# A change to a kernel

A Trainium2 kernel in Tile for eight cores. Each change is traced through the code before it is run; then its result is given, and at the end why.

## The inputs

From the reference program:

~~~python
kernel_name = 'mk_early_fusion_d1_tok_img1024_r4_d7e3c1'
~~~

The reference program's inputs, by name, type and shape, before any split over the cores:

~~~text
x: bfloat16 [32, 3, 96, 96]
txt: bfloat16 [32, 77, 256]
L0_tok_W_lin: bfloat16 [256, 768]
L0_tok_b_lin: bfloat16 [256]
L0_tok_class_token: bfloat16 [1, 1, 256]
L0_tok_position_embeddings: bfloat16 [1, 37, 256]
L0_attn_Wq: bfloat16 [256, 256]
L0_attn_Wk: bfloat16 [256, 256]
L0_attn_Wv: bfloat16 [256, 256]
L0_attn_Wo: bfloat16 [256, 256]
L0_ffn_gate_w: bfloat16 [8, 256]
L0_ffn_expert_w: bfloat16 [8, 256, 256]
~~~

## The kernel

This version passes the check below.

~~~python
import numpy as np
import ml_dtypes
import concourse.bass as bass
import concourse.tile as tile
from concourse import mybir
from concourse.libnrt import PhysicalAddress, get_dma_mask_from_physical, logical_to_physical_core_id
BF = mybir.dt.bfloat16
F32 = mybir.dt.float32
ALU = mybir.AluOpType
AF = mybir.ActivationFunctionType
AX = mybir.AxisListType
ALL = ("core_a", "core_b", "hbm")
def input_shard_spec():
    return {
        "x": (ALL, None, None, None),
        "txt": (ALL, None, None),
        "L0_ffn_expert_w": (ALL, None, None),
    }
def _consts():
    ident = np.eye(128, dtype=np.float32)
    s39 = np.zeros((128, 128), np.float32)
    stx = np.zeros((128, 2, 128), np.float32)
    for i in range(2):
        for p in range(37):
            s39[p, i * 64 + p] = 1
        s39[37, i * 64 + 1 : i * 64 + 37] = 1
        s39[38, i * 64] = 1
    for i in range(2):
        for s in range(27):
            stx[s, i, i * 64 + 37 + s] = 1
    ones2 = np.zeros((128, 2), np.float32)
    ones2[:64, 0] = 1
    ones2[64:, 1] = 1
    mf = np.zeros((128, 4), np.float32)
    for p in range(128):
        mf[p, 1 + 2 * ((p // 16) % 2)] = 1
    return np.concatenate([ident, s39, stx.reshape(128, 256), ones2, mf], 1)
def kernel(tc, ins, outs):
    nc = tc.nc
    x, txt = ins["x"], ins["txt"]
    wl, bl = ins["L0_tok_W_lin"], ins["L0_tok_b_lin"]
    cls, pos = ins["L0_tok_class_token"], ins["L0_tok_position_embeddings"]
    wq, wk, wv, wo = (ins["L0_attn_W" + n] for n in "qkvo")
    gw, ew = ins["L0_ffn_gate_w"], ins["L0_ffn_expert_w"]
    out = outs[0]
    cb_np = _consts()
    NCB = cb_np.shape[1]
    cb_d = nc.inline_tensor(cb_np.astype(ml_dtypes.bfloat16))
    PE, DV, AC, PO, SP = nc.tensor, nc.vector, nc.scalar, nc.gpsimd, nc.sync
    EPS = 1e-5
    PT_ = PhysicalAddress
    with tc.sbuf_pool(name="sb", bufs=1) as sb, \
         tc.sbuf_pool(name="sm", bufs=4) as sm, \
         tc.sbuf_pool(name="ym", bufs=6) as ymp, \
         tc.psum_pool(name="ph", bufs=1) as ph, \
         tc.psum_pool(name="pw", bufs=5) as pw:
        lab = [sb.tile([128, 8, 256], BF, name=f"lab{t}") for t in range(2)]
        lcd = sb.tile([100, 8, 2, 256], BF, name="lcd")
        eT = sb.tile([128, 8, 512], BF, name="eT")
        with tc.collective(replica_groups=[list(range(8))],
                           shared_outs=[lab[0][:], lab[1][:], lcd[:], eT[:]], sems=4) as cc:
            s_e, s_cd, s_a, s_b = cc.sems
            xt = sb.tile([128, 4, 64, 16], BF, name="xt")
            xt32 = xt[:].bitcast(F32)
            wl_s = sb.tile([128, 2, 2, 1024], BF, name="wl_s")
            wl32 = wl_s[:].bitcast(F32)
            DV.memset(wl32[:, :, :, 384:512], 0.0)
            DV.memset(xt32[:, :, 0:1, :], 0.0)
            DV.memset(xt32[:, :, 37:64, :], 0.0)
            DV.memset(xt32[32:64, :, 1:37, :], 0.0)
            cb = sb.tile([128, NCB], BF, name="cb")
            AC.dma_start(cb[:], cb_d[:, :])
            SP.dma_start(wl_s[:, :, 0, 0:768], wl.rearrange("(t p) f -> p t f", p=128))
            mh = sb.tile([128, 1], F32, name="mh")
            for c in range(3):
                eng = (SP, AC, PO)[c]
                for b in range(4):
                    eng.dma_start(
                        xt[c * 16 : c * 16 + 16, b, 1:37, :].rearrange("p (a w) x -> p a (w x)", a=6),
                        x[b, c].rearrange("(a y) w -> y a w", y=16))
            PO.memset(mh[:], -0.5)
            ew_s = sb.tile([128, 2, 256], BF, name="ew_s")
            SP.dma_start(ew_s[:], ew[0].rearrange("(t p) c -> p t c", p=128))
            tb = sb.tile([100, 2, 256], BF, name="tb")
            for i in range(2):
                SP.dma_start(tb[50 * i : 50 * i + 50], txt.rearrange("(t i) s d -> i s t d", i=2)[i, 27:77])
            gs = sb.tile([8, 256], BF, name="gs")
            PO.dma_start(gs[:], gw[:, :])
            ta = sb.tile([27, 4, 256], BF, name="ta")
            PO.dma_start(ta[:], txt[:, 0:27, :].rearrange("b s d -> s b d"))
            pb = sb.tile([39, 256], BF, name="pb")
            AC.dma_start(pb[0:37, :], pos[0])
            SP.dma_start(pb[37:38, :], bl.rearrange("(o d) -> o d", o=1))
            AC.dma_start(pb[38:39, :], cls[0])
            wsb = {}
            for n, w_ in (("k", wk), ("q", wq), ("v", wv), ("o", wo)):
                wsb[n] = sb.tile([128, 2, 256], BF, name="w" + n)
                SP.dma_start(wsb[n][:], w_.rearrange("(t p) e -> p t e", p=128))
            ident = cb[:, 0:128]
            ones2 = cb[:, 512:514]
            mf = cb[:, 514:518].bitcast(F32)
            vb = sb.tile([128, 2, 2, 8, 34], BF, name="vb")
            PO.memset(vb[:], 0.0)
            PO.tensor_copy(vb[:, :, :, :, 32:34].rearrange("p t i j o -> p (t i j) o"),
                           ones2.unsqueeze(1).to_broadcast([128, 32, 2]))
            idf = sb.tile([128, 128], F32, name="idf")
            PO.tensor_copy(idf[:], ident)
            wT = sb.tile([128, 8, 2, 128], BF, name="wT")
            for t in range(2):
                DV.tensor_copy(wl_s[:, t, 1, 0:760], wl_s[:, t, 0, 8:768])
            wl_v = wl_s[:].rearrange("p t h (f x) -> p t (h f) x", x=16)
            for g in range(4):
                tp = pw.tile([128, 2, 2, 128], BF, name="tp", tag="w")
                for j in range(2):
                    for t in range(2):
                        PE.transpose(tp[:, j, t, :], wl_v[:, t, :, 2 * g + j], ident)
                (AC.copy if g % 2 else DV.tensor_copy)(wT[:, 2 * g : 2 * g + 2], tp[:])
            for b in range(4):
                DV.tensor_copy(xt[64:128, b, 1:37, 0:8], xt[0:64, b, 1:37, 8:16])
            H = [ph.tile([128, 256], F32, name=f"H{t}") for t in range(2)]
            for t in range(2):
                for j in range(8):
                    PE.matmul(H[t][:], xt[:, 2 * t : 2 * t + 2, :, j].rearrange("p i s -> p (i s)"),
                              wT[:, j].rearrange("p t d -> p (t d)"), start=(j == 0), stop=False, skip_group_check=True)
                for i in range(2):
                    PE.matmul(H[t][:], cb[0:27, 256 + 128 * i : 384 + 128 * i], ta[:, 2 * t + i, :], start=False, stop=False, skip_group_check=True)
                PE.matmul(H[t][:], cb[0:39, 128:256], pb[:], start=False, stop=True, skip_group_check=True)
            gT = sb.tile([128, 2, 8], F32, name="gT")
            tg = pw.tile([128, 2, 8], BF, name="tg", tag="w")
            for c in range(2):
                PE.transpose(tg[:, c, :], gs[:, c * 128 : c * 128 + 128], ident[:8, :8])
            DV.tensor_copy(gT[:], tg[:])
            eo = sb.tile([128, 2, 2, 128], BF, name="eo")
            tpe = pw.tile([128, 2, 2, 128], BF, name="tpe", tag="w")
            for c in range(2):
                for t in range(2):
                    PE.transpose(tpe[:, c, t, :], ew_s[:, t, c * 128 : c * 128 + 128], ident)
            AC.mul(eo[:], tpe[:], 0.5)
            inc = cc.remote_dma_broadcast_einops(eT[:], eo[:].rearrange("p c t d -> p (c t d)"),
                                                 remote_sem=s_e, repeat="R p f -> S p R f")
            cc.wait_inc(s_e, inc, acquire=[eT[:]])
            def stats(src, T):
                st = sm.tile([128, 6], F32, name="st")
                mv = sm.tile([128, 2], F32, name="mv")
                rs = sm.tile([128, 1], F32, name="rs")
                DV.bn_stats(st[:T], src)
                DV.bn_aggr(mv[:T], st[:T])
                ve = sm.tile([128, 1], F32, name="ve")
                PO.tensor_scalar(ve[:T], mv[:T, 1:2], EPS, None, ALU.add)
                PO.tensor_tensor(rs[:T], ve[:T], mh[:T], ALU.pow)
                return mv, rs
            km = sb.tile([128, 2, 2, 2, 2, 64], BF, name="km")
            qs = sb.tile([128, 2, 2, 128], BF, name="qs")
            for t in range(2):
                mv, rs = stats(H[t][:], 128)
                xh = sm.tile([128, 256], BF, name="xh")
                DV.tensor_scalar(xh[:], H[t][:], mv[:, 0:1], rs[:], ALU.subtract, ALU.mult)
                tpx = pw.tile([128, 2, 128], BF, name="tpx", tag="w")
                for c in range(2):
                    PE.transpose(tpx[:, c, :], xh[:, c * 128 : c * 128 + 128], ident)
                xD = sb.tile([128, 2, 128], BF, name=f"xD{t}")
                AC.copy(xD[:], tpx[:])
                kp = pw.tile([128, 2, 128], F32, name="kp", tag="w")
                qp = pw.tile([128, 2, 128], F32, name="qp", tag="w")
                vp = pw.tile([128, 2, 8, 16], F32, name="vp", tag="w")
                for n, dst in (("k", kp), ("q", qp)):
                    for e in range(2):
                        for c in range(2):
                            PE.matmul(dst[:, e, :], wsb[n][:, c, e * 128 : e * 128 + 128], xD[:, c, :],
                                      start=(c == 0), stop=(c == 1), skip_group_check=True)
                kv = kp[:].rearrange("p e (i k) -> p e i k", i=2)
                DV.tensor_scalar(km[:, t, :, :, 0, :], kv, mf[:, 0:1], None, ALU.mult)
                AC.activation(km[:, t, :, :, 1, :], kv, AF.Copy, scale=mf[:, 1:2])
                AC.copy(qs[:, t], qp[:])
                for o in range(2):
                    for i in range(2):
                        for c in range(2):
                            PE.matmul(vp[64 * o : 64 * o + 64, i], xD[:, c, 64 * i : 64 * i + 64],
                                      wsb["v"][:, c, :].rearrange("p (j o d) -> p o j d", o=2, d=16)[:, o],
                                      start=(c == 0 and i == 0), stop=(c == 1 and i == 1), skip_group_check=True)
                for o in range(2):
                    (DV.tensor_copy, AC.copy)[o](
                        vb[64 * o : 64 * o + 64, t, :, :, 16 * o : 16 * o + 16].rearrange("p i j d -> p (i j) d"),
                        vp[64 * o : 64 * o + 64].rearrange("p i j d -> p (i j) d"))
            Pt = sb.tile([128, 4, 4, 128], BF, name="Pt")
            S = []
            for r in range(4):
                S.append(pw.tile([128, 2, 2, 2, 64], F32, name="S", tag="w"))
            for t in range(2):
                for e in range(2):
                    for r in range(4):
                        for i in range(2):
                            rows = slice(32 * r, 32 * r + 32)
                            PE.matmul(S[r][64 * i : 64 * i + 64, t, e],
                                      qs[rows, t, e, 64 * i : 64 * i + 64],
                                      km[rows, t, e, i].rearrange("p o k -> p (o k)"),
                                      start=(t == 0 and e == 0), stop=False, skip_group_check=True)
            for r in range(4):
                nm = sm.tile([128, 8], BF, name="nm")
                sv = S[r][:].rearrange("p t e o k -> p (t e o) k")
                with nc.allow_low_precision(reason="row max rounded to bf16"):
                    DV.tensor_reduce(nm[:], sv, axis=AX.X, op=ALU.max, negate=True)
                PE.matmul(sv, ident, nm[:].unsqueeze(2).to_broadcast([128, 8, 64]), start=False, stop=True, skip_group_check=True)
                pr = sm.tile([128, 4, 128], BF, name="pr")
                AC.activation(pr[:].rearrange("p a b -> p (a b)"), S[r][:].rearrange("p t e o k -> p (t e o k)"), AF.Exp, scale=0.25)
                tp = pw.tile([128, 4, 128], BF, name="tpp", tag="w")
                for a in range(4):
                    PE.transpose(tp[:, a, :], pr[:, a, :], ident)
                (DV.tensor_copy if r < 2 else AC.copy)(Pt[:, r], tp[:])
            for t in range(2):
                cp = pw.tile([128, 2, 4, 34], F32, name="cp", tag="w")
                for e in range(2):
                    for r in range(4):
                        for i in range(2):
                            PE.matmul(cp[64 * i : 64 * i + 64, e, r, :], Pt[:, r, 2 * t + e, 64 * i : 64 * i + 64],
                                      vb[:, t, i, 4 * e + r, :], start=(e == 0 and r == 0), stop=True, skip_group_check=True)
                rd = sm.tile([128, 8, 2], F32, name="rd")
                cv = cp[:].rearrange("p e r d -> p (e r) d")
                DV.reciprocal(rd[:], cv[:, :, 32:34])
                cn = sm.tile([128, 256], BF, name="cn")
                DV.tensor_tensor(cn[:].rearrange("p (j o d) -> p j o d", j=8, o=2),
                                 cv[:, :, 0:32].rearrange("p j (o d) -> p j o d", o=2),
                                 rd[:].unsqueeze(3).to_broadcast([128, 8, 2, 16]), ALU.mult)
                tpc = pw.tile([128, 2, 128], BF, name="tpc", tag="w")
                for c in range(2):
                    PE.transpose(tpc[:, c, :], cn[:, c * 128 : c * 128 + 128], ident)
                cT = sb.tile([128, 2, 128], BF, name=f"cT{t}")
                AC.copy(cT[:], tpc[:])
                for e in range(2):
                    PE.matmul(H[t][:], cT[:, e, :], wsb["o"][:, e, :], start=False, stop=(e == 1), skip_group_check=True)
            def moe(src, T, acc, nm, dst):
                mv, rs = stats(src, T)
                nrs = sm.tile([128, 1], F32, name="nrs")
                PO.tensor_scalar(nrs[:T], rs[:T], -0.5, None, ALU.mult)
                hc = sm.tile([128, 256], F32, name="hc")
                DV.tensor_scalar(hc[:T], src, mv[:T, 0:1], None, ALU.subtract)
                tpx = pw.tile([128, 2, 128], F32, name="tpm", tag="w")
                for c in range(2):
                    PE.transpose(tpx[:, c, :T], hc[:T, c * 128 : c * 128 + 128], idf[:T, :T])
                xT = sm.tile([128, 2, 128], BF, name="xT")
                xTf = sm.tile([128, 2, 128], F32, name="xTf")
                DV.tensor_copy(xTf[:, :, :T], tpx[:, :, :T])
                AC.copy(xT[:, :, :T], tpx[:, :, :T])
                lg = pw.tile([128, 8], F32, name="lg", tag="w")
                for c in range(2):
                    PE.matmul(lg[:T], xTf[:, c, :T], gT[:, c, :], start=(c == 0), stop=(c == 1))
                top = sm.tile([128, 8], F32, name="top")
                DV.max(top[:T], lg[:T])
                nt = sm.tile([128, 1], F32, name="nt")
                DV.tensor_scalar(nt[:T], top[:T, 0:1], top[:T, 1:2], nrs[:T], ALU.add, ALU.mult)
                th = sm.tile([128, 8], F32, name="th")
                AC.activation(th[:T], lg[:T], AF.Tanh, bias=nt[:T], scale=rs[:T])
                mk = sm.tile([128, 8], F32, name="mk")
                DV.tensor_scalar(mk[:T], lg[:T], top[:T, 1:2], rs[:T], ALU.is_ge, ALU.mult)
                we = sm.tile([128, 8], F32, name="we")
                DV.scalar_tensor_tensor(we[:T], th[:T], 1.0, mk[:T], ALU.add, ALU.mult)
                for q in range(4):
                    ep = pw.tile([128, 2, 256], F32, name="ep", tag="w")
                    for c in range(2):
                        PE.matmul(ep[:T], xT[:, c, :T], eT[:, 2 * q : 2 * q + 2, 256 * c : 256 * c + 256],
                                  start=(c == 0), stop=(c == 1))
                    ye = ymp.tile([128, 2, 256], BF, name="ye")
                    if q % 2 == 0:
                        DV.tensor_tensor(ye[:T], ep[:T], we[:T, 2 * q : 2 * q + 2].unsqueeze(2).to_broadcast([T, 2, 256]), ALU.mult)
                    else:
                        for a in range(2):
                            w1 = we[:T, 2 * q + a : 2 * q + a + 1]
                            if q == 3 and a == 0:
                                DV.tensor_scalar(ye[:T, a, :], ep[:T, a, :], w1, None, ALU.mult)
                            else:
                                AC.activation(ye[:T, a, :], ep[:T, a, :], AF.Copy, scale=w1)
                    for a in range(2):
                        PE.matmul(acc[:T], ident[:T, :T], ye[:T, a, :], start=False, stop=(q == 3 and a == 1), skip_group_check=True)
                DV.tensor_copy(dst, acc[:T])
            for t in range(2):
                acc = ph.tile([128, 256], F32, name="acc", tag="acc")
                PE.matmul(acc[:100], ident[:100, :100], tb[:, t, :], start=True, stop=False, skip_group_check=True)
                moe(tb[:, t, :], 100, acc, f"c{t}", lcd[:, 0, t, :])
            for t in range(2):
                moe(H[t][:], 128, H[t], f"b{t}", lab[t][:, 0, :])
            o5 = out.rearrange("(r t i) s d -> t i s r d", t=2, i=2)
            o4 = out.rearrange("(r i) s d -> i s r d", i=2)
            PA = {}
            def arms(engines, rank0, others):
                for arm in tc.SwitchCoreId(engines):
                    lg_ = arm.logical
                    rank = lg_ % 8
                    base = lg_ - rank
                    phys = [logical_to_physical_core_id(base % 128 + k, arm.node_id_4, trn_type="TRN2") for k in range(8)]
                    assert phys[rank] == arm.pa.phys
                    if rank == 0:
                        tot = sum(bin(get_dma_mask_from_physical(phys[k], phys[0])).count("1") for k in range(1, 8))
                        rank0(tot)
                    else:
                        tgt = PT_.from_phys(phys[0], node_id=arm.node_id_4)
                        mask = get_dma_mask_from_physical(phys[rank], phys[0])
                        others(rank, dict(pid=tgt.pnc, routing_id=tgt.rid, dma_engine_mask=mask))
            def r0_cd(tot):
                cc.wait_entry_barrier(synchronizes=[lcd[:]])
                cc.wait_inc(s_cd, tot, acquire=[lcd[:]])
                for i in range(2):
                    SP.dma_start(o4[i, 64:114], lcd[50 * i : 50 * i + 50].rearrange("p r t d -> p (r t) d"))
            def rk_cd(rank, kw):
                cc.remote_dma(lcd[:, rank].rearrange("p t d -> p (t d)"), lcd[:, 0].rearrange("p t d -> p (t d)"), remote_sem=s_cd, **kw)
            def r0_ab(tot):
                for t, s_ in ((0, s_a), (1, s_b)):
                    cc.wait_inc(s_, tot, acquire=[lab[t][:]])
                    for i in range(2):
                        SP.dma_start(o5[t, i, 0:64], lab[t][64 * i : 64 * i + 64])
            def rk_ab(rank, kw):
                for t, s_ in ((0, s_a), (1, s_b)):
                    cc.remote_dma(lab[t][:, rank], lab[t][:, 0], remote_sem=s_, **kw)
            ENG = [mybir.EngineType.Pool, mybir.EngineType.SP]
            arms(ENG, r0_cd, rk_cd)
            arms(ENG, r0_ab, rk_ab)
~~~

## The check

Each version is built for the chip and then run in the instruction-level simulator with its race detector on. The run must end, and the outputs must be finite and agree with the reference within bounds. A version can fail by a data race, a semaphore race, a deadlock, NaN or inf, wrong values, a read of memory that it has not written, or a refusal by the build. The simulator fills memory that was never written with NaN and refuses most reads of bytes that still belong to an earlier tile. Tile gives a tile its slot at its first write; tiles of one tag take their slots in the order in which the code first writes them, while other ready work may be reordered; a deadlock over slots is found when the kernel is built. The race detector takes semaphore waits and drains, with what follows from them, as order. Queue order serves between TensorE's matmuls and transposes, except in the row-tile case below; on another engine it does not order a compute instruction's write after an earlier compute instruction's read, whatever the distance. It also counts as data races, when nothing orders them, two engines on one PSUM bank and 32-partition quadrant, reads included; two matmuls from different row tiles of one tiling mode into one bank and quadrant; and two Pool instructions in which different Q7 cores both read or both write the same 16 partitions, the cores being counted from each operand's start partition. A wait on an engine's compute instruction covers its earlier compute instructions. Most reads of SBUF or PSUM bytes last written under another tensor's name are refused, padding included.

## Change 1, to the kernel above

~~~diff
--- before.py
+++ after.py
@@ -53,7 +53,7 @@
          tc.sbuf_pool(name="sm", bufs=4) as sm, \
          tc.sbuf_pool(name="ym", bufs=6) as ymp, \
          tc.psum_pool(name="ph", bufs=1) as ph, \
-         tc.psum_pool(name="pw", bufs=5) as pw:
+         tc.psum_pool(name="pw", bufs=6) as pw:
         lab = [sb.tile([128, 8, 256], BF, name=f"lab{t}") for t in range(2)]
         lcd = sb.tile([100, 8, 2, 256], BF, name="lcd")
         eT = sb.tile([128, 8, 512], BF, name="eT")
@@ -62,222 +62,356 @@
             s_e, s_cd, s_a, s_b = cc.sems
             xt = sb.tile([128, 4, 64, 16], BF, name="xt")
             xt32 = xt[:].bitcast(F32)
-            wl_s = sb.tile([128, 2, 2, 1024], BF, name="wl_s")
-            wl32 = wl_s[:].bitcast(F32)
-            DV.memset(wl32[:, :, :, 384:512], 0.0)
-            DV.memset(xt32[:, :, 0:1, :], 0.0)
-            DV.memset(xt32[:, :, 37:64, :], 0.0)
-            DV.memset(xt32[32:64, :, 1:37, :], 0.0)
+            wl_s = [sb.tile([128, 2, 64, 16], BF, name=f"wl{t}") for t in range(2)]
+            zz = sb.tile([128, 512], BF, name="zz")
+            dm = sb.tile([128, 1], F32, name="dm")
+            mh = sb.tile([128, 1], F32, name="mh")
             cb = sb.tile([128, NCB], BF, name="cb")
-            AC.dma_start(cb[:], cb_d[:, :])
-            SP.dma_start(wl_s[:, :, 0, 0:768], wl.rearrange("(t p) f -> p t f", p=128))
-            mh = sb.tile([128, 1], F32, name="mh")
-            for c in range(3):
-                eng = (SP, AC, PO)[c]
-                for b in range(4):
-                    eng.dma_start(
-                        xt[c * 16 : c * 16 + 16, b, 1:37, :].rearrange("p (a w) x -> p a (w x)", a=6),
-                        x[b, c].rearrange("(a y) w -> y a w", y=16))
-            PO.memset(mh[:], -0.5)
             ew_s = sb.tile([128, 2, 256], BF, name="ew_s")
-            SP.dma_start(ew_s[:], ew[0].rearrange("(t p) c -> p t c", p=128))
             tb = sb.tile([100, 2, 256], BF, name="tb")
-            for i in range(2):
-                SP.dma_start(tb[50 * i : 50 * i + 50], txt.rearrange("(t i) s d -> i s t d", i=2)[i, 27:77])
             gs = sb.tile([8, 256], BF, name="gs")
-            PO.dma_start(gs[:], gw[:, :])
             ta = sb.tile([27, 4, 256], BF, name="ta")
-            PO.dma_start(ta[:], txt[:, 0:27, :].rearrange("b s d -> s b d"))
             pb = sb.tile([39, 256], BF, name="pb")
-            AC.dma_start(pb[0:37, :], pos[0])
-            SP.dma_start(pb[37:38, :], bl.rearrange("(o d) -> o d", o=1))
-            AC.dma_start(pb[38:39, :], cls[0])
-            wsb = {}
-            for n, w_ in (("k", wk), ("q", wq), ("v", wv), ("o", wo)):
-                wsb[n] = sb.tile([128, 2, 256], BF, name="w" + n)
-                SP.dma_start(wsb[n][:], w_.rearrange("(t p) e -> p t e", p=128))
+            wsb = {n: sb.tile([128, 2, 256], BF, name="w" + n) for n in "kqvo"}
+            vb = sb.tile([128, 2, 2, 8, 34], BF, name="vb")
+            wT = sb.tile([128, 8, 2, 128], BF, name="wT")
+            gT = sb.tile([128, 2, 8], BF, name="gT")
+            eo = sb.tile([128, 2, 2, 128], BF, name="eo")
+            km = sb.tile([128, 2, 2, 2, 2, 64], BF, name="km")
+            qs = sb.tile([128, 2, 2, 128], BF, name="qs")
+            xD = [sb.tile([128, 2, 128], BF, name=f"xD{t}") for t in range(2)]
+            cT = [sb.tile([128, 2, 128], BF, name=f"cT{t}") for t in range(2)]
+            Pt = sb.tile([128, 4, 4, 128], BF, name="Pt")
+            H = [ph.tile([128, 256], F32, name=f"H{t}") for t in range(2)]
             ident = cb[:, 0:128]
             ones2 = cb[:, 512:514]
             mf = cb[:, 514:518].bitcast(F32)
-            vb = sb.tile([128, 2, 2, 8, 34], BF, name="vb")
-            PO.memset(vb[:], 0.0)
-            PO.tensor_copy(vb[:, :, :, :, 32:34].rearrange("p t i j o -> p (t i j) o"),
-                           ones2.unsqueeze(1).to_broadcast([128, 32, 2]))
-            idf = sb.tile([128, 128], F32, name="idf")
-            PO.tensor_copy(idf[:], ident)
-            wT = sb.tile([128, 8, 2, 128], BF, name="wT")
-            for t in range(2):
-                DV.tensor_copy(wl_s[:, t, 1, 0:760], wl_s[:, t, 0, 8:768])
-            wl_v = wl_s[:].rearrange("p t h (f x) -> p t (h f) x", x=16)
-            for g in range(4):
-                tp = pw.tile([128, 2, 2, 128], BF, name="tp", tag="w")
-                for j in range(2):
+            def wtile(shape, dt, name):
+                return pw.tile(shape, dt, name=name, tag="w")
+            def ldx(eng, c, b):
+                eng.dma_start(
+                    xt[c * 16 : c * 16 + 16, b, 1:37, :].rearrange("p (a w) x -> p a (w x)", a=6),
+                    x[b, c].rearrange("(a y) w -> y a w", y=16))
+            with tc.manual_schedule():
+                DV.memset(zz[:].bitcast(F32), 0.0)
+                DV.memset(dm[:], 0.0)
+                DV.memset(xt32[32:64, :, 1:37, 0:4], 0.0)
+                for t in range(2):
+                    for h in range(2):
+                        DV.memset(wl_s[t][:].bitcast(F32)[:, h, 48:64, 0:4], 0.0)
+                for b in range(4):
+                    DV.memset(xt32[:, b, 0:1, 0:4], 0.0)
+                    DV.memset(xt32[:, b, 37:64, 0:4], 0.0)
+                for t in range(2):
+                    SP.dma_start(wl_s[t][:, 0, 0:48, :].rearrange("p f x -> p (f x)"), wl[t * 128 : t * 128 + 128, :])
+                AC.dma_start(cb[:], cb_d[:, :])
+                AC.dma_start(ew_s[:], ew[0].rearrange("(t p) c -> p t c", p=128))
+                for b in range(4):
+                    ldx(SP, 0, b)
+                for b in range(4):
+                    ldx(PO, 1, b)
+                ldx(AC, 2, 0)
+                ldx(AC, 2, 1)
+                ldx(PO, 2, 2)
+                ldx(PO, 2, 3)
+                for i in range(2):
+                    SP.dma_start(tb[50 * i : 50 * i + 50], txt.rearrange("(t i) s d -> i s t d", i=2)[i, 27:77])
+                SP.dma_start(gs[:], gw[:, :])
+                AC.dma_start(pb[0:37, :], pos[0])
+                SP.dma_start(ta[:], txt[:, 0:27, :].rearrange("b s d -> s b d"))
+                SP.dma_start(pb[37:38, :], bl.rearrange("(o d) -> o d", o=1))
+                SP.dma_start(pb[38:39, :], cls[0])
+                for n, w_ in (("k", wk), ("q", wq), ("v", wv), ("o", wo)):
+                    SP.dma_start(wsb[n][:], w_.rearrange("(t p) e -> p t e", p=128))
+                PO.memset(mh[:], -0.5)
+                PO.memset(vb[:], 0.0)
+                PO.tensor_copy(vb[:, :, :, :, 32:34].rearrange("p t i j o -> p (t i j) o"),
+                               ones2.unsqueeze(1).to_broadcast([128, 32, 2]))
+                warm = wtile([128, 512], F32, "warm")
+                for k in range(7):
+                    PE.matmul(warm[:], zz[:, 0:128], zz[:], start=True, stop=True)
+                AC.activation(dm[:], dm[:], AF.Exp)
+                for t in range(2):
+                    DV.tensor_copy(wl_s[t][:, 1, 0:48, 0:8], wl_s[t][:, 0, 0:48, 8:16])
+                def wtr(g, ev):
+                    tp = wtile([128, 2, 2, 128], BF, "tp")
+                    for j in range(2):
+                        for t in range(2):
+                            PE.transpose(tp[:, j, t, :], wl_s[t][:].rearrange("p h f x -> p (h f) x")[:, :, 2 * g + j], ident)
+                    ev(wT[:, 2 * g : 2 * g + 2], tp[:])
+                def xcp(b):
+                    DV.tensor_copy(xt[64:128, b, 1:37, 0:8], xt[0:64, b, 1:37, 8:16])
+                wtr(0, DV.tensor_copy)
+                wtr(1, AC.copy)
+                tpe = wtile([128, 2, 2, 128], BF, "tpe")
+                for c in range(2):
                     for t in range(2):
-                        PE.transpose(tp[:, j, t, :], wl_v[:, t, :, 2 * g + j], ident)
-                (AC.copy if g % 2 else DV.tensor_copy)(wT[:, 2 * g : 2 * g + 2], tp[:])
-            for b in range(4):
-                DV.tensor_copy(xt[64:128, b, 1:37, 0:8], xt[0:64, b, 1:37, 8:16])
-            H = [ph.tile([128, 256], F32, name=f"H{t}") for t in range(2)]
-            for t in range(2):
-                for j in range(8):
-                    PE.matmul(H[t][:], xt[:, 2 * t : 2 * t + 2, :, j].rearrange("p i s -> p (i s)"),
-                              wT[:, j].rearrange("p t d -> p (t d)"), start=(j == 0), stop=False, skip_group_check=True)
-                for i in range(2):
-                    PE.matmul(H[t][:], cb[0:27, 256 + 128 * i : 384 + 128 * i], ta[:, 2 * t + i, :], start=False, stop=False, skip_group_check=True)
-                PE.matmul(H[t][:], cb[0:39, 128:256], pb[:], start=False, stop=True, skip_group_check=True)
-            gT = sb.tile([128, 2, 8], F32, name="gT")
-            tg = pw.tile([128, 2, 8], BF, name="tg", tag="w")
-            for c in range(2):
-                PE.transpose(tg[:, c, :], gs[:, c * 128 : c * 128 + 128], ident[:8, :8])
-            DV.tensor_copy(gT[:], tg[:])
-            eo = sb.tile([128, 2, 2, 128], BF, name="eo")
-            tpe = pw.tile([128, 2, 2, 128], BF, name="tpe", tag="w")
-            for c in range(2):
-                for t in range(2):
-                    PE.transpose(tpe[:, c, t, :], ew_s[:, t, c * 128 : c * 128 + 128], ident)
-            AC.mul(eo[:], tpe[:], 0.5)
-            inc = cc.remote_dma_broadcast_einops(eT[:], eo[:].rearrange("p c t d -> p (c t d)"),
-                                                 remote_sem=s_e, repeat="R p f -> S p R f")
-            cc.wait_inc(s_e, inc, acquire=[eT[:]])
-            def stats(src, T):
-                st = sm.tile([128, 6], F32, name="st")
-                mv = sm.tile([128, 2], F32, name="mv")
-                rs = sm.tile([128, 1], F32, name="rs")
-                DV.bn_stats(st[:T], src)
-                DV.bn_aggr(mv[:T], st[:T])
-                ve = sm.tile([128, 1], F32, name="ve")
-                PO.tensor_scalar(ve[:T], mv[:T, 1:2], EPS, None, ALU.add)
-                PO.tensor_tensor(rs[:T], ve[:T], mh[:T], ALU.pow)
-                return mv, rs
-            km = sb.tile([128, 2, 2, 2, 2, 64], BF, name="km")
-            qs = sb.tile([128, 2, 2, 128], BF, name="qs")
-            for t in range(2):
-                mv, rs = stats(H[t][:], 128)
-                xh = sm.tile([128, 256], BF, name="xh")
-                DV.tensor_scalar(xh[:], H[t][:], mv[:, 0:1], rs[:], ALU.subtract, ALU.mult)
-                tpx = pw.tile([128, 2, 128], BF, name="tpx", tag="w")
-                for c in range(2):
-                    PE.transpose(tpx[:, c, :], xh[:, c * 128 : c * 128 + 128], ident)
-                xD = sb.tile([128, 2, 128], BF, name=f"xD{t}")
-                AC.copy(xD[:], tpx[:])
-                kp = pw.tile([128, 2, 128], F32, name="kp", tag="w")
-                qp = pw.tile([128, 2, 128], F32, name="qp", tag="w")
-                vp = pw.tile([128, 2, 8, 16], F32, name="vp", tag="w")
-                for n, dst in (("k", kp), ("q", qp)):
-                    for e in range(2):
+                        PE.transpose(tpe[:, c, t, :], ew_s[:, t, c * 128 : c * 128 + 128], ident)
+                AC.mul(eo[:], tpe[:], 0.5)
+                wtr(2, DV.tensor_copy)
+                xcp(0)
+                xcp(1)
+                wtr(3, DV.tensor_copy)
+                xcp(2)
+                xcp(3)
+                inc = cc.remote_dma_broadcast_einops(eT[:], eo[:].rearrange("p c t d -> p (c t d)"),
+                                                     remote_sem=s_e, repeat="R p f -> S p R f")
+                cc.wait_inc(s_e, inc, acquire=[eT[:]])
+                def embed(t):
+                    for j in range(8):
+                        PE.matmul(H[t][:], xt[0:112, 2 * t : 2 * t + 2, :, j].rearrange("p i s -> p (i s)"),
+                                  wT[0:112, j].rearrange("p t d -> p (t d)"), start=(j == 0), stop=False, skip_group_check=True)
+                    for i in range(2):
+                        PE.matmul(H[t][:], cb[0:27, 256 + 128 * i : 384 + 128 * i], ta[:, 2 * t + i, :], start=False, stop=False, skip_group_check=True)
+                    PE.matmul(H[t][:], cb[0:39, 128:256], pb[:], start=False, stop=True, skip_group_check=True)
+                class Z:
+                    pass
+                def stats(z, src, T):
+                    z.src, z.T = src, T
+                    st = sm.tile([128, 6], F32, name="st")
+                    z.mv = sm.tile([128, 2], F32, name="mv")
+                    DV.bn_stats(st[:T], src)
+                    DV.bn_aggr(z.mv[:T], st[:T])
+                def rstd(z):
+                    T = z.T
+                    ve = sm.tile([128, 1], F32, name="ve")
+                    z.rs = sm.tile([128, 1], F32, name="rs")
+                    PO.tensor_scalar(ve[:T], z.mv[:T, 1:2], EPS, None, ALU.add)
+                    PO.tensor_tensor(z.rs[:T], ve[:T], mh[:T], ALU.pow)
+                def hi(z):
+                    T = z.T
+                    z.hi = sm.tile([128, 256], BF, name="hi")
+                    DV.tensor_scalar(z.hi[:T], z.src, z.mv[:T, 0:1], None, ALU.subtract)
+                def lo(z):
+                    T = z.T
+                    z.lo = sm.tile([128, 256], BF, name="lo")
+                    DV.scalar_tensor_tensor(z.lo[:T], z.src, z.mv[:T, 0:1], z.hi[:T], ALU.subtract, ALU.subtract)
+                def tr(src, T, dst, ev):
+                    tp = wtile([128, 2, 128], BF, "tpx")
+                    for c in range(2):
+                        PE.transpose(tp[:, c, :T], src[:T, c * 128 : c * 128 + 128], ident[:T, :T])
+                    ev(dst[:, :, :T], tp[:, :, :T])
+                def tr_hi(z):
+                    z.xT = sm.tile([128, 2, 128], BF, name="xT")
+                    tr(z.hi, z.T, z.xT, AC.copy)
+                def tr_lo(z):
+                    z.xL = sm.tile([128, 2, 128], BF, name="xL")
+                    tr(z.lo, z.T, z.xL, DV.tensor_copy)
+                def logits(z):
+                    z.lg = wtile([128, 8], F32, "lg")
+                    n = 0
+                    for s_ in (z.xT, z.xL):
                         for c in range(2):
-                            PE.matmul(dst[:, e, :], wsb[n][:, c, e * 128 : e * 128 + 128], xD[:, c, :],
-                                      start=(c == 0), stop=(c == 1), skip_group_check=True)
-                kv = kp[:].rearrange("p e (i k) -> p e i k", i=2)
-                DV.tensor_scalar(km[:, t, :, :, 0, :], kv, mf[:, 0:1], None, ALU.mult)
-                AC.activation(km[:, t, :, :, 1, :], kv, AF.Copy, scale=mf[:, 1:2])
-                AC.copy(qs[:, t], qp[:])
-                for o in range(2):
-                    for i in range(2):
-                        for c in range(2):
-                            PE.matmul(vp[64 * o : 64 * o + 64, i], xD[:, c, 64 * i : 64 * i + 64],
-                                      wsb["v"][:, c, :].rearrange("p (j o d) -> p o j d", o=2, d=16)[:, o],
-                                      start=(c == 0 and i == 0), stop=(c == 1 and i == 1), skip_group_check=True)
-                for o in range(2):
-                    (DV.tensor_copy, AC.copy)[o](
-                        vb[64 * o : 64 * o + 64, t, :, :, 16 * o : 16 * o + 16].rearrange("p i j d -> p (i j) d"),
-                        vp[64 * o : 64 * o + 64].rearrange("p i j d -> p (i j) d"))
-            Pt = sb.tile([128, 4, 4, 128], BF, name="Pt")
-            S = []
-            for r in range(4):
-                S.append(pw.tile([128, 2, 2, 2, 64], F32, name="S", tag="w"))
-            for t in range(2):
-                for e in range(2):
-                    for r in range(4):
-                        for i in range(2):
-                            rows = slice(32 * r, 32 * r + 32)
-                            PE.matmul(S[r][64 * i : 64 * i + 64, t, e],
-                                      qs[rows, t, e, 64 * i : 64 * i + 64],
-                                      km[rows, t, e, i].rearrange("p o k -> p (o k)"),
-                                      start=(t == 0 and e == 0), stop=False, skip_group_check=True)
-            for r in range(4):
-                nm = sm.tile([128, 8], BF, name="nm")
-                sv = S[r][:].rearrange("p t e o k -> p (t e o) k")
-                with nc.allow_low_precision(reason="row max rounded to bf16"):
-                    DV.tensor_reduce(nm[:], sv, axis=AX.X, op=ALU.max, negate=True)
-                PE.matmul(sv, ident, nm[:].unsqueeze(2).to_broadcast([128, 8, 64]), start=False, stop=True, skip_group_check=True)
-                pr = sm.tile([128, 4, 128], BF, name="pr")
-                AC.activation(pr[:].rearrange("p a b -> p (a b)"), S[r][:].rearrange("p t e o k -> p (t e o k)"), AF.Exp, scale=0.25)
-                tp = pw.tile([128, 4, 128], BF, name="tpp", tag="w")
-                for a in range(4):
-                    PE.transpose(tp[:, a, :], pr[:, a, :], ident)
-                (DV.tensor_copy if r < 2 else AC.copy)(Pt[:, r], tp[:])
-            for t in range(2):
-                cp = pw.tile([128, 2, 4, 34], F32, name="cp", tag="w")
-                for e in range(2):
-                    for r in range(4):
-                        for i in range(2):
-                            PE.matmul(cp[64 * i : 64 * i + 64, e, r, :], Pt[:, r, 2 * t + e, 64 * i : 64 * i + 64],
-                                      vb[:, t, i, 4 * e + r, :], start=(e == 0 and r == 0), stop=True, skip_group_check=True)
-                rd = sm.tile([128, 8, 2], F32, name="rd")
-                cv = cp[:].rearrange("p e r d -> p (e r) d")
-                DV.reciprocal(rd[:], cv[:, :, 32:34])
-                cn = sm.tile([128, 256], BF, name="cn")
-                DV.tensor_tensor(cn[:].rearrange("p (j o d) -> p j o d", j=8, o=2),
-                                 cv[:, :, 0:32].rearrange("p j (o d) -> p j o d", o=2),
-                                 rd[:].unsqueeze(3).to_broadcast([128, 8, 2, 16]), ALU.mult)
-                tpc = pw.tile([128, 2, 128], BF, name="tpc", tag="w")
-                for c in range(2):
-                    PE.transpose(tpc[:, c, :], cn[:, c * 128 : c * 128 + 128], ident)
-                cT = sb.tile([128, 2, 128], BF, name=f"cT{t}")
-                AC.copy(cT[:], tpc[:])
-                for e in range(2):
-                    PE.matmul(H[t][:], cT[:, e, :], wsb["o"][:, e, :], start=False, stop=(e == 1), skip_group_check=True)
-            def moe(src, T, acc, nm, dst):
-                mv, rs = stats(src, T)
-                nrs = sm.tile([128, 1], F32, name="nrs")
-                PO.tensor_scalar(nrs[:T], rs[:T], -0.5, None, ALU.mult)
-                hc = sm.tile([128, 256], F32, name="hc")
-                DV.tensor_scalar(hc[:T], src, mv[:T, 0:1], None, ALU.subtract)
-                tpx = pw.tile([128, 2, 128], F32, name="tpm", tag="w")
-                for c in range(2):
-                    PE.transpose(tpx[:, c, :T], hc[:T, c * 128 : c * 128 + 128], idf[:T, :T])
-                xT = sm.tile([128, 2, 128], BF, name="xT")
-                xTf = sm.tile([128, 2, 128], F32, name="xTf")
-                DV.tensor_copy(xTf[:, :, :T], tpx[:, :, :T])
-                AC.copy(xT[:, :, :T], tpx[:, :, :T])
-                lg = pw.tile([128, 8], F32, name="lg", tag="w")
-                for c in range(2):
-                    PE.matmul(lg[:T], xTf[:, c, :T], gT[:, c, :], start=(c == 0), stop=(c == 1))
-                top = sm.tile([128, 8], F32, name="top")
-                DV.max(top[:T], lg[:T])
-                nt = sm.tile([128, 1], F32, name="nt")
-                DV.tensor_scalar(nt[:T], top[:T, 0:1], top[:T, 1:2], nrs[:T], ALU.add, ALU.mult)
-                th = sm.tile([128, 8], F32, name="th")
-                AC.activation(th[:T], lg[:T], AF.Tanh, bias=nt[:T], scale=rs[:T])
-                mk = sm.tile([128, 8], F32, name="mk")
-                DV.tensor_scalar(mk[:T], lg[:T], top[:T, 1:2], rs[:T], ALU.is_ge, ALU.mult)
-                we = sm.tile([128, 8], F32, name="we")
-                DV.scalar_tensor_tensor(we[:T], th[:T], 1.0, mk[:T], ALU.add, ALU.mult)
-                for q in range(4):
-                    ep = pw.tile([128, 2, 256], F32, name="ep", tag="w")
+                            PE.matmul(z.lg[: z.T], s_[:, c, : z.T], gT[:, c, :], start=(n == 0), stop=(n == 3))
+                            n += 1
+                def gate(z):
+                    T = z.T
+                    top = sm.tile([128, 8], F32, name="top")
+                    DV.max(top[:T], z.lg[:T])
+                    nt = sm.tile([128, 1], F32, name="nt")
+                    DV.tensor_scalar(nt[:T], top[:T, 0:1], top[:T, 1:2], -0.5, ALU.add, ALU.mult)
+                    df = sm.tile([128, 8], F32, name="df")
+                    DV.tensor_scalar(df[:T], z.lg[:T], nt[:T], None, ALU.add)
+                    th = sm.tile([128, 8], F32, name="th")
+                    AC.activation(th[:T], df[:T], AF.Tanh, scale=z.rs[:T])
+                    mk = sm.tile([128, 8], F32, name="mk")
+                    DV.tensor_scalar(mk[:T], z.lg[:T], top[:T, 1:2], z.rs[:T], ALU.is_ge, ALU.mult)
+                    z.we = sm.tile([128, 8], F32, name="we")
+                    DV.scalar_tensor_tensor(z.we[:T], th[:T], 1.0, mk[:T], ALU.add, ALU.mult)
+                def ex_mm(z, q):
+                    ep = wtile([128, 2, 256], F32, "ep")
+                    z.ep = getattr(z, "ep", {})
+                    z.ep[q] = ep
                     for c in range(2):
-                        PE.matmul(ep[:T], xT[:, c, :T], eT[:, 2 * q : 2 * q + 2, 256 * c : 256 * c + 256],
+                        PE.matmul(ep[: z.T], z.xT[:, c, : z.T], eT[:, 2 * q : 2 * q + 2, 256 * c : 256 * c + 256],
                                   start=(c == 0), stop=(c == 1))
+                def ex_sc(z, q, eng):
+                    T, ep = z.T, z.ep[q]
                     ye = ymp.tile([128, 2, 256], BF, name="ye")
-                    if q % 2 == 0:
-                        DV.tensor_tensor(ye[:T], ep[:T], we[:T, 2 * q : 2 * q + 2].unsqueeze(2).to_broadcast([T, 2, 256]), ALU.mult)
+                    z.ye = getattr(z, "ye", {})
+                    z.ye[q] = ye
+                    if eng is DV:
+                        DV.tensor_tensor(ye[:T], ep[:T], z.we[:T, 2 * q : 2 * q + 2].unsqueeze(2).to_broadcast([T, 2, 256]), ALU.mult)
                     else:
                         for a in range(2):
-                            w1 = we[:T, 2 * q + a : 2 * q + a + 1]
-                            if q == 3 and a == 0:
-                                DV.tensor_scalar(ye[:T, a, :], ep[:T, a, :], w1, None, ALU.mult)
-                            else:
-                                AC.activation(ye[:T, a, :], ep[:T, a, :], AF.Copy, scale=w1)
+                            AC.activation(ye[:T, a, :], ep[:T, a, :], AF.Copy, scale=z.we[:T, 2 * q + a : 2 * q + a + 1])
+                def ex_ac(z, q, last=False):
+                    T = z.T
                     for a in range(2):
-                        PE.matmul(acc[:T], ident[:T, :T], ye[:T, a, :], start=False, stop=(q == 3 and a == 1), skip_group_check=True)
-                DV.tensor_copy(dst, acc[:T])
-            for t in range(2):
-                acc = ph.tile([128, 256], F32, name="acc", tag="acc")
-                PE.matmul(acc[:100], ident[:100, :100], tb[:, t, :], start=True, stop=False, skip_group_check=True)
-                moe(tb[:, t, :], 100, acc, f"c{t}", lcd[:, 0, t, :])
-            for t in range(2):
-                moe(H[t][:], 128, H[t], f"b{t}", lab[t][:, 0, :])
+                        PE.matmul(z.acc[:T], ident[:T, :T], z.ye[q][:T, a, :], start=False, stop=(last and a == 1), skip_group_check=True)
+                def acc_cd(z, t):
+                    z.acc = wtile([128, 256], F32, "acc")
+                    PE.matmul(z.acc[:100], ident[:100, :100], tb[:, t, :], start=True, stop=False, skip_group_check=True)
+                A, B, C, D = Z(), Z(), Z(), Z()
+                def proj(t):
+                    kp = wtile([128, 2, 128], F32, "kp")
+                    qp = wtile([128, 2, 128], F32, "qp")
+                    vp = wtile([128, 2, 8, 16], F32, "vp")
+                    for n, dst in (("k", kp), ("q", qp)):
+                        for e in range(2):
+                            for c in range(2):
+                                PE.matmul(dst[:, e, :], wsb[n][:, c, e * 128 : e * 128 + 128], xD[t][:, c, :],
+                                          start=(c == 0), stop=(c == 1), skip_group_check=True)
+                    for o in range(2):
+                        for i in range(2):
+                            for c in range(2):
+                                PE.matmul(vp[64 * o : 64 * o + 64, i], xD[t][:, c, 64 * i : 64 * i + 64],
+                                          wsb["v"][:, c, :].rearrange("p (j o d) -> p o j d", o=2, d=16)[:, o],
+                                          start=(c == 0 and i == 0), stop=(c == 1 and i == 1), skip_group_check=True)
+                    kv = kp[:].rearrange("p e (i k) -> p (e i) k", i=2)
+                    kd = km[:, t].rearrange("p e i o k -> p (e i) o k")
+                    for o in range(2):
+                        DV.tensor_scalar(kd[:, :, o, :], kv, mf[:, o : o + 1], None, ALU.mult)
+                    AC.copy(qs[:, t], qp[:])
+                    for o in range(2):
+                        AC.copy(vb[64 * o : 64 * o + 64, t, :, :, 16 * o : 16 * o + 16].rearrange("p i j d -> p (i j) d"),
+                                vp[64 * o : 64 * o + 64].rearrange("p i j d -> p (i j) d"))
+                def xh(z, t):
+                    z.xh = sm.tile([128, 256], BF, name="xh")
+                    DV.tensor_scalar(z.xh[:], z.src, z.mv[:, 0:1], z.rs[:], ALU.subtract, ALU.mult)
+                tg = wtile([128, 2, 8], BF, "tg")
+                for c in range(2):
+                    PE.transpose(tg[:, c, :], gs[:, c * 128 : c * 128 + 128], ident[:8, :8])
+                DV.tensor_copy(gT[:], tg[:])
+                embed(0)
+                for z, t in ((C, 0), (D, 1)):
+                    stats(z, tb[:, t, :], 100)
+                    rstd(z)
+                    hi(z)
+                    lo(z)
+                embed(1)
+                stats(A, H[0][:], 128)
+                rstd(A)
+                stats(B, H[1][:], 128)
+                rstd(B)
+                tr_hi(C)
+                tr_lo(C)
+                logits(C)
+                xh(A, 0)
+                tr(A.xh, 128, xD[0], AC.copy)
+                gate(C)
+                proj_order = None
+                xh(B, 1)
+                proj(0)
+                tr(B.xh, 128, xD[1], AC.copy)
+                acc_cd(C, 0)
+                ex_mm(C, 0)
+                ex_mm(C, 1)
+                ex_sc(C, 0, DV)
+                ex_sc(C, 1, AC)
+                proj(1)
+                ex_mm(C, 2)
+                ex_sc(C, 2, DV)
+                ex_ac(C, 0)
+                ex_ac(C, 1)
+                S = [wtile([128, 2, 2, 2, 64], F32, "S") for r in range(4)]
+                for t in range(2):
+                    for e in range(2):
+                        for r in range(4):
+                            for i in range(2):
+                                rows = slice(32 * r, 32 * r + 32)
+                                PE.matmul(S[r][64 * i : 64 * i + 64, t, e],
+                                          qs[rows, t, e, 64 * i : 64 * i + 64],
+                                          km[rows, t, e, i].rearrange("p o k -> p (o k)"),
+                                          start=(t == 0 and e == 0), stop=False, skip_group_check=True)
+                ex_ac(C, 2)
+                nm, pr = [None] * 4, [None] * 4
+                def smax(r):
+                    nm[r] = sm.tile([128, 8], BF, name="nm")
+                    with nc.allow_low_precision(reason="row max rounded to bf16"):
+                        DV.tensor_reduce(nm[r][:], S[r][:].rearrange("p t e o k -> p (t e o) k"), axis=AX.X, op=ALU.max, negate=True)
+                def ssub(r):
+                    PE.matmul(S[r][:].rearrange("p t e o k -> p (t e o) k"), ident,
+                              nm[r][:].unsqueeze(2).to_broadcast([128, 8, 64]), start=False, stop=True, skip_group_check=True)
+                def sexp(r):
+                    pr[r] = sm.tile([128, 4, 128], BF, name="pr")
+                    AC.activation(pr[r][:].rearrange("p a b -> p (a b)"), S[r][:].rearrange("p t e o k -> p (t e o k)"), AF.Exp, scale=0.25)
+                def ptr(r, ev):
+                    tp = wtile([128, 4, 128], BF, "tpp")
+                    for a in range(4):
+                        PE.transpose(tp[:, a, :], pr[r][:, a, :], ident)
+                    ev(Pt[:, r], tp[:])
+                smax(0)
+                ssub(0)
+                sexp(0)
+                smax(1)
+                ssub(1)
+                sexp(1)
+                smax(2)
+                ssub(2)
+                smax(3)
+                ptr(0, DV.tensor_copy)
+                sexp(2)
+                ssub(3)
+                ptr(1, DV.tensor_copy)
+                sexp(3)
+                ptr(2, AC.copy)
+                ptr(3, DV.tensor_copy)
+                cps, cns = [None] * 2, [None] * 2
+                def pv(t):
+                    cp = cps[t] = wtile([128, 2, 4, 34], F32, "cp")
+                    for r in range(4):
+                        for e in range(2):
+                            for i in range(2):
+                                PE.matmul(cp[64 * i : 64 * i + 64, e, r, :], Pt[:, r, 2 * t + e, 64 * i : 64 * i + 64],
+                                          vb[:, t, i, 4 * e + r, :], start=(e == 0 and r == 0), stop=True, skip_group_check=True)
+                def ctx(t):
+                    rd = sm.tile([128, 8, 2], F32, name="rd")
+                    cv = cps[t][:].rearrange("p e r d -> p (e r) d")
+                    DV.reciprocal(rd[:], cv[:, :, 32:34])
+                    cns[t] = sm.tile([128, 256], BF, name="cn")
+                    DV.tensor_tensor(cns[t][:].rearrange("p (j o d) -> p j o d", j=8, o=2),
+                                     cv[:, :, 0:32].rearrange("p j (o d) -> p j o d", o=2),
+                                     rd[:].unsqueeze(3).to_broadcast([128, 8, 2, 16]), ALU.mult)
+                def wout(t):
+                    for e in range(2):
+                        PE.matmul(H[t][:], cT[t][:, e, :], wsb["o"][:, e, :], start=False, stop=(e == 1), skip_group_check=True)
+                pv(0)
+                pv(1)
+                ctx(0)
+                tr(cns[0], 128, cT[0], AC.copy)
+                ctx(1)
+                wout(0)
+                tr(cns[1], 128, cT[1], AC.copy)
+                ex_mm(C, 3)
+                ex_sc(C, 3, AC)
+                wout(1)
+                stats(A, H[0][:], 128)
+                rstd(A)
+                hi(A)
+                lo(A)
+                tr_hi(A)
+                stats(B, H[1][:], 128)
+                rstd(B)
+                tr_lo(A)
+                logits(A)
+                ex_ac(C, 3, True)
+                hi(B)
+                gate(A)
+                AC.copy(lcd[:, 0, 0, :], C.acc[:100])
+                lo(B)
+                tr_hi(B)
+                tr_lo(B)
+                logits(B)
+                tr_hi(D)
+                tr_lo(D)
+                logits(D)
+                gate(B)
+                gate(D)
+                acc_cd(D, 1)
+                for q in range(4):
+                    ex_mm(D, q)
+                    ex_sc(D, q, (DV, AC)[q % 2])
+                    ex_ac(D, q, q == 3)
+                AC.copy(lcd[:, 0, 1, :], D.acc[:100])
+                for z, t in ((A, 0), (B, 1)):
+                    z.acc = H[t]
+                    for q in range(4):
+                        ex_mm(z, q)
+                        ex_sc(z, q, (DV, AC)[q % 2])
+                    for q in range(4):
+                        ex_ac(z, q, q == 3)
+                    AC.copy(lab[t][:, 0, :], z.acc[:])
             o5 = out.rearrange("(r t i) s d -> t i s r d", t=2, i=2)
             o4 = out.rearrange("(r i) s d -> i s r d", i=2)
             PA = {}
~~~

### Trace

1. The hunks.
 - `pw` goes from 5 to 6 slots. The `acc` tag leaves `ph`, so `ph` holds H0 and H1.
 - `wl_s` becomes two tiles [128,2,64,16]. `zz` and `dm` are new, `idf` goes, `gT` becomes bf16.
 - The memsets of `wl_s` and `xt` shrink to fp32 columns 0:4. DMAs change queues. Everything up to the last expert block sits under `tc.manual_schedule()`.
 - Warm-up matmuls and an early Exp are added. `embed` contracts over partitions 0:112.
 - `moe` splits into `stats`, `rstd`, `hi`, `lo`, `tr`, `logits`, `gate`, `ex_*`; the fp32 transposes become a bf16 hi/lo pair. Streams A, B, C, D interleave.
 - `km` is written by VectorE only, `vb` values by ScalarE only, and `pv` loops r outside e. The output arms are unchanged.

2. PSUM total. Before: H0, H1, acc and 5 slots make 8 banks. Now: H0, H1 and 6 slots make 8. That fits.

3. Can slots of tag "w" deadlock? The first-write order starts warm, tp, tp, tpe, tp, tp, tg, then C's two `tpx`, `lg`, A's `tpx`, kp, qp, vp, B's `tpx`, then C's `acc`. That `acc` lives until `AC.copy(lcd[:, 0, 0, :], C.acc[:100])`. Slots come from a free pool, so other tiles pass round it. The peak is the four S tiles plus `acc`, which is 5. `ptr(0)` takes the sixth slot, and `ptr(1)` can take the one freed by S[0] after `sexp(0)`, written earlier. kp, qp, vp of `proj(1)` beside `acc`, ep0 and ep1 make 6; `ex_mm(C, 2)` then needs one back, and `ex_sc(C, 0, DV)` was written before it. Each needed release has its accessors earlier in the code, so no cycle follows.

4. The `sm` tags, 4 slots each. `rs` is made for C, D, A, B, then A and B again. D's stays until `gate(D)`, but C's was last read in `gate(C)` and A's and B's first ones in `xh`, all earlier. `hi`, `lo`, `xT`, `xL`, `we` are made exactly four times each. `ye` has 6 slots; A holds four until its `ex_ac` loop, which precedes B's scaling. Closed.

5. Are all transposed `wl_s` bytes written? The transposes read x = 2g+j, from 0 to 7, over 128 (h f) rows. h=0, f 0:48 comes by DMA; h=1, f 0:48, x 0:8 by `DV.tensor_copy(wl_s[t][:, 1, 0:48, 0:8], wl_s[t][:, 0, 0:48, 8:16])`; f 48:64, fp32 0:4 (bf16 0:8), by memset for both h. Old h=1 at 16f+x held source 16f+x+8, so the values agree. Closed.

6. The same question for `xt`. The DMAs write partitions 0:16, 16:32 and 32:48 at f 1:37, all 16 x. The old memset `xt32[32:64, :, 1:37, :]` covered x 0:16 of partitions 32:64. The new one, `DV.memset(xt32[32:64, :, 1:37, 0:4], 0.0)`, covers fp32 0:4, that is bf16 x 0:8. So partitions 48:64, f 1:37, x 8:16 have no writer; the other memsets touch only f 0 and f 37:64, at x 0:8.
 Does anything read them? `DV.tensor_copy(xt[64:128, b, 1:37, 0:8], xt[0:64, b, 1:37, 8:16])` takes source partitions 0:64. For b=0 its last 16 partitions read 36 × 8 never-written elements each, and likewise for b=1, 2, 3. The results land in partitions 112:128, x 0:8.

7. Does that garbage reach the result? `embed` takes `xt[0:112, ...]` and `wT[0:112, j]`, so partitions 112:128 stay out of the contraction. Rows 48:64 at x 0:8 are zeroed, and f 0 and 37:64 are zeroed on all partitions. H would therefore be finite. wT rows 112:128 are zero padding, so dropping them loses nothing. The copy itself still reads NaN-filled bytes, and the check lists a read of memory that was not written as a fault, whether or not the value is used.

8. The arithmetic of hi/lo. hi is bf16(src−mean), and lo is the bf16 remainder by `scalar_tensor_tensor`; their sum keeps about 16 bits. `gs` is bf16, so bf16 `gT` loses nothing. In `lo`, C and D have two SBUF tensor inputs, both starting at partition 0; A and B have one PSUM input, which satisfies the one-PSUM-input rule for VectorE in the Trainium skill's PSUM page. Closed.

9. Gating. nt = −0.5(top0+top1), df = lg+nt, th = tanh(rs·df). The old form was tanh(rs·lg + (top0+top1)(−0.5·rs)): equal. `mk` and `we` are unchanged, with the 0.5 still in `eo`.

10. `km`: the view "p e i o k -> p (e i) o k" matches kv's (e i) order, and mf has two fp32 columns for o = 0, 1. `pv`: the first matmul per half is still e=0, r=0 with start. By the Trainium skill's PSUM page, `first_mm` clears the bank for the quadrants written; the halves i cover different quadrants, so one start each suffices.

11. The C accumulator. `acc_cd` starts over partitions 0:100, and later `ex_ac` calls add without start into a bank no other live tile shares. For A and B, `hi` and `lo` read H before their `ex_ac` writes it. Closed.

12. Warm-up and others. `zz` and `dm` are memset first; `warm` is never read. No new Pool instruction touches PSUM: `rstd` uses SBUF `mv`, `ve`, `mh`. The broadcast is written before its `wait_inc`, so each core sends before it waits. How `manual_schedule` places these is not printed.

13. Weighing. Slots, banks, gating and accumulation close. One fault stands on every schedule: the `xcp` copies read partitions 48:64 at x 8:16, which lost their memset. The 0:112 contraction keeps the NaN out of the outputs, so survival depends on the simulator overlooking a copy of unwritten bytes; that is the doubt left. The forecast is a refusal at the first `xcp`, as a read of memory never written.

Verdict before the run: it reads memory that it has not written, or goes out of bounds (chance of passing: 30 in 100).

### Result

The version read memory that it had not written, or went out of bounds.

~~~text
concourse.bass_interp.WorkerFailure: Worker process crashed during simulation: 1 (exit code 1), 2 (exit code 1), 3 (exit code 1), 4 (exit code 1), 5 (exit code 1), 6 (exit code 1), 7 (exit code 1), 8 (exit code 1)
Worker 1 raised RuntimeError: Attempt to read data for sbuf tensor xt_117 (id: 10) accessed memory that's partially uninitialized
(The other workers' errors are in this exception's `raised`, and on stderr.)
~~~

## Trying a fix

Step 6 found it: `xt_117`, "partially uninitialized" on all 8 workers, is `xt`, whose partitions 48:64 at x 8:16 `xcp` reads unwritten. The copy needs only the 48 loaded rows, since `embed` stops at 112; this keeps the narrowed memset.

~~~diff
--- before.py
+++ after.py
@@ -141,5 +141,5 @@
                     ev(wT[:, 2 * g : 2 * g + 2], tp[:])
                 def xcp(b):
-                    DV.tensor_copy(xt[64:128, b, 1:37, 0:8], xt[0:64, b, 1:37, 8:16])
+                    DV.tensor_copy(xt[64:112, b, 1:37, 0:8], xt[0:48, b, 1:37, 8:16])
                 wtr(0, DV.tensor_copy)
                 wtr(1, AC.copy)
~~~

The three image loads fill partitions 0:48 at every x, so `xcp` reads only written bytes. It writes 64:112, exactly the upper rows that `embed` reads; f 0 and 37:64 keep their memsets. No space or slot is added. The doubt is a race or wrong value in the later reordered stages, which the crash at the start would have hidden; their traced reads look complete. Chance of passing: 82 in 100.

The patched version passed the check.

The run confirms that the unwritten read is gone and that the crash hid no further fault the check can see; the patched version was not run on a chip. All eight workers crashed in the first run, but only worker 1's error, which names `xt_117`, is printed. The patch cures the fault: the copy leaves out the 16 source partitions that no load fills. It gives up no part of the change and adds no order. Restoring all 16 columns in the memset of partitions 32:64 is another place to mend.

## Why change 1 failed

The deciding rule is the check's: a `tensor_copy` that reads SBUF memory never written is refused, whether or not the value is used. Before the change, `DV.memset(xt32[32:64, :, 1:37, :], 0.0)` zeroed all 16 bf16 columns, so the same copy found zeros in partitions 48:64.

On a chip (not run) the copy would move stale bits into partitions 112:128, which no matmul contracts; the code shows the result unharmed, so only the checker objects.

The trace in hindsight. The forecast before the first run was right. Step 6 decided it, and step 7 rightly kept the garbage out of `embed`.

Step 3 is false in its peak, not in its order: "The peak is the four S tiles plus `acc`, which is 5" does not hold. The same step itself counts 6 for `proj(1)` beside `acc`, ep0 and ep1, and the tile of `ex_mm(C, 2)` can still be held while the S tiles are written.

The result settles the doubt in step 13, whether the simulator would overlook an unused copy. The patched version passed with the slots, gating and accumulation of the other steps unchanged.

To carry over. When a change narrows a memset to the columns that the final matmul needs, check every intermediate copy's source range, columns and partitions alike, against the remaining writers, even where the copied values are never used.
